# Finer block placement (UNIT 2, SPREAD 20) with the PSUM accumulator banks regrouped by feature half

A Trainium2 kernel in raw Bass, reviewed for correctness before it was run.

## The reference

~~~python
import numpy as np
import jax
import jax.numpy as jnp
def _softmax(x, axis=-1):
    return jax.nn.softmax(x, axis=axis)
def _gelu(x):
    return jax.nn.gelu(x, approximate=True)
def _silu(x):
    return jax.nn.silu(x)
def _sigmoid(x):
    return jax.nn.sigmoid(x)
def _layernorm(x, axis=-1, eps=1e-05):
    m = jnp.mean(x, axis=axis, keepdims=True)
    v = jnp.var(x, axis=axis, keepdims=True)
    return (x - m) / jnp.sqrt(v + eps)
def _scatter_add(tgt, idx, src, axis=0):
    return tgt.at[idx].add(src)
def _segment_sum(src, seg, n):
    return jax.ops.segment_sum(src, seg, n)
kernel_name = 'mk_gnn_ffn_d1_gnn_r16_15f1ed'
def setup_inputs(seed: int=0):
    np.random.seed(seed)
    _w = jnp.asarray
    def _rec_inputs():
        import jax
        import jax.numpy as jnp
        _gk = jax.random.key(seed)
        x = -0.0003713 + 1 * jax.random.normal(jax.random.fold_in(_gk, 1), (3125, 256), jnp.float32)
        src = jax.random.randint(jax.random.fold_in(_gk, 2), (50000,), 0, 3125, jnp.int32)
        dst = jnp.minimum((3125 * jax.random.uniform(jax.random.fold_in(_gk, 3), (50000,)) ** 2.0).astype(jnp.int32), 49999)
        _o = jnp.argsort(dst, stable=True)
        src = src[_o]
        dst = dst[_o]
        return (x, src, dst)
    x, src, dst = _rec_inputs()
    def _L0_gnn_setup():
        import jax, jax.numpy as jnp
        import numpy as np
        N = 3125
        E = 12500
        H = 8
        C = 256
        IN = 256
        NEG_SLOPE = 0.2
        EPS = 1e-16
        key = jax.random.key(seed)
        k1, k2, k3, k4, k5, k6 = jax.random.split(key, 6)
        glorot = lambda k, shape, fan: jax.random.normal(k, shape, jnp.float32) * np.sqrt(2.0 / fan)
        x = jax.random.normal(k1, (N, IN), jnp.float32)
        edge_index = jax.random.randint(k2, (2, E), 0, N, jnp.int32)
        W = glorot(k3, (IN, H * C), IN + H * C)
        att_src = glorot(k4, (H, C), C)
        att_dst = glorot(k5, (H, C), C)
        bias = jnp.zeros((C,), jnp.float32)
        return {'x': x, 'edge_index': edge_index, 'W': W, 'att_src': att_src, 'att_dst': att_dst, 'bias': bias}
    _L0_gnn_all = _L0_gnn_setup()
    _L0_gnn_in = {k: v for k, v in _L0_gnn_all.items() if k in ('W', 'att_src', 'att_dst', 'bias')}
    del _L0_gnn_all
    def _L0_ffn_setup():
        import jax, jax.numpy as jnp
        import numpy as np
        NUM_EXPERTS = 8
        TOP_K = 2
        B, S, D = (8, 512, 256)
        def _moe(tokens, router_w, w1, b1, w2, b2):
            N = tokens.shape[0]
            E = router_w.shape[0]
            logits = tokens.astype(jnp.float32) @ router_w.astype(jnp.float32).T
            probs = jax.nn.softmax(logits, axis=-1)
            rw, re = jax.lax.top_k(probs, TOP_K)
            if TOP_K > 1:
                rw = rw / jnp.maximum(rw.sum(-1, keepdims=True), 1e-12)
            rw = rw.astype(tokens.dtype)
            combine = jnp.zeros((N, E), tokens.dtype).at[jnp.arange(N)[:, None], re].set(rw)
            out = tokens
            for e in range(E):
                h = jax.nn.gelu(tokens @ w1[e] + b1[e], approximate=False)
                y = h @ w2[e] + b2[e]
                out = out + combine[:, e:e + 1] * y
            return out
        key = jax.random.key(seed)
        ks = jax.random.split(key, 4)
        scale = 1.0 / np.sqrt(D).astype(np.float32)
        return {'input_embeddings': jax.random.normal(ks[0], (B, S, D), jnp.float32), 'router_w': jax.random.normal(ks[1], (NUM_EXPERTS, D), jnp.float32) * scale, 'w1': jax.random.normal(ks[2], (NUM_EXPERTS, D, D), jnp.float32) * scale, 'b1': jnp.zeros((NUM_EXPERTS, D), jnp.float32), 'w2': jax.random.normal(ks[3], (NUM_EXPERTS, D, D), jnp.float32) * scale, 'b2': jnp.zeros((NUM_EXPERTS, D), jnp.float32)}
    _L0_ffn_all = _L0_ffn_setup()
    _L0_ffn_in = {k: v for k, v in _L0_ffn_all.items() if k in ('router_w', 'w1', 'b1', 'w2', 'b2')}
    del _L0_ffn_all
    return {'x': x, 'src': src, 'dst': dst, 'L0_gnn_W': _L0_gnn_in['W'], 'L0_gnn_att_src': _L0_gnn_in['att_src'], 'L0_gnn_att_dst': _L0_gnn_in['att_dst'], 'L0_gnn_bias': _L0_gnn_in['bias'], 'L0_ffn_router_w': _L0_ffn_in['router_w'], 'L0_ffn_w1': _L0_ffn_in['w1'], 'L0_ffn_b1': _L0_ffn_in['b1'], 'L0_ffn_w2': _L0_ffn_in['w2'], 'L0_ffn_b2': _L0_ffn_in['b2']}
def reference(x, src, dst, L0_gnn_W, L0_gnn_att_src, L0_gnn_att_dst, L0_gnn_bias, L0_ffn_router_w, L0_ffn_w1, L0_ffn_b1, L0_ffn_w2, L0_ffn_b2):
    import jax
    import jax.numpy as jnp
    def _L0_gnn_ref(x, edge_index, W, att_src, att_dst, bias):
        import jax, jax.numpy as jnp
        import numpy as np
        N = 3125
        E = 12500
        H = 8
        C = 256
        IN = 256
        NEG_SLOPE = 0.2
        EPS = 1e-16
        h = (x @ W).reshape(N, H, C)
        a_src = jnp.einsum('nhc,hc->nh', h, att_src)
        a_dst = jnp.einsum('nhc,hc->nh', h, att_dst)
        src, dst = (edge_index[0], edge_index[1])
        e = jax.nn.leaky_relu(a_src[src] + a_dst[dst], NEG_SLOPE)
        m = jax.ops.segment_max(e, dst, num_segments=N)
        e = jnp.exp(e - m[dst])
        denom = jax.ops.segment_sum(e, dst, num_segments=N)
        alpha = e / (denom[dst] + EPS)
        msg = h[src] * alpha[:, :, None]
        out = jax.ops.segment_sum(msg, dst, num_segments=N)
        return out.mean(axis=1) + bias
    def _L0_ffn_ref(input_embeddings, router_w, w1, b1, w2, b2):
        import jax, jax.numpy as jnp
        import numpy as np
        NUM_EXPERTS = 8
        TOP_K = 2
        B, S, D = (8, 512, 256)
        def _moe(tokens, router_w, w1, b1, w2, b2):
            N = tokens.shape[0]
            E = router_w.shape[0]
            logits = tokens.astype(jnp.float32) @ router_w.astype(jnp.float32).T
            probs = jax.nn.softmax(logits, axis=-1)
            rw, re = jax.lax.top_k(probs, TOP_K)
            if TOP_K > 1:
                rw = rw / jnp.maximum(rw.sum(-1, keepdims=True), 1e-12)
            rw = rw.astype(tokens.dtype)
            combine = jnp.zeros((N, E), tokens.dtype).at[jnp.arange(N)[:, None], re].set(rw)
            out = tokens
            for e in range(E):
                h = jax.nn.gelu(tokens @ w1[e] + b1[e], approximate=False)
                y = h @ w2[e] + b2[e]
                out = out + combine[:, e:e + 1] * y
            return out
        b, s, d = input_embeddings.shape
        tokens = input_embeddings.reshape(b * s, d)
        return _moe(tokens, router_w, w1, b1, w2, b2).reshape(b, s, d)
    edge_index = jnp.stack([src, dst])
    x = x + _L0_gnn_ref(_layernorm(x, axis=-1), edge_index, L0_gnn_W, L0_gnn_att_src, L0_gnn_att_dst, L0_gnn_bias)
    x = x + _L0_ffn_ref(_layernorm(x, axis=-1)[None], L0_ffn_router_w, L0_ffn_w1, L0_ffn_b1, L0_ffn_w2, L0_ffn_b2)[0]
    return x
_drawn_inputs = setup_inputs
def setup_inputs(seed=0):
    import zlib
    import numpy as np
    out = dict(_drawn_inputs(seed))
    spreads = {'L0_gnn_bias': (0.0, 0.1), 'L0_ffn_b1': (0.0, 0.327), 'L0_ffn_b2': (0.0, 0.1)}
    factors = {'L0_gnn_att_dst': 3.394}
    for name, (base, spread) in spreads.items():
        noise = np.random.default_rng([zlib.crc32(name.encode()), seed]).standard_normal(out[name].shape)
        drawn = base * np.exp(spread * noise) if base else spread * noise
        out[name] = jnp.asarray(drawn.astype(out[name].dtype))
    for name, factor in factors.items():
        out[name] = (out[name] * factor).astype(out[name].dtype)
    return out
~~~

## The kernel before

This version passed the check below.

Parts that the change does not touch are left out, as marked.

~~~python
from contextlib import ExitStack
import concourse.bass as bass
from concourse import mybir
F32 = mybir.dt.float32
I32 = mybir.dt.int32
U32 = mybir.dt.uint32
U8 = mybir.dt.uint8
ALU = mybir.AluOpType
ACT = mybir.ActivationFunctionType
AX_X = mybir.AxisListType.X
P = 128
BIG = 1e30
LN_EPS = 1e-5
SOFTMAX_EPS = 1e-16
NEG_SLOPE = 0.2
RSQRT_MAGIC = float(0x5F3759DF)
NEWTON_STEPS = 3
STAGE2_LINKS = 8
INV_SQRT_LINKS = 4 + 3 * NEWTON_STEPS
CHUNKS = 16
HOME = 32
UNIT = 4
SPREAD = 22
OVER = SPREAD - UNIT
SLOTS = HOME + OVER
HOMES = P // HOME
G_RING = 16
HALF = 8
A_RING = 8
GROUP = 4
ACC_RING = 4
SCORE_LAG = 2
UNROLL = 5
def gat_moe_kernel(nc, x, src, dst, W, att_src, att_dst, gnn_bias, router_w, w1, b1, w2, b2, out):
    N, D = x.shape
    E = src.shape[0]
    H, C = att_src.shape
    NX = router_w.shape[0]
    TILES = -(-N // P)
    FULL = N // P
    LAST = N - FULL * P
    EC = E // CHUNKS
    BLK = P - 3
    KB = EC // BLK
    NB = E // BLK
    NS = TILES * HOMES
    assert EC * CHUNKS == E and KB * BLK == EC and H * CHUNKS == P and D == 2 * P
    assert D == 2 * P and C == D and NB % G_RING == 0 and TILES % UNROLL == 0 and KB % UNROLL == 0
    assert TILES % 2 == 1 and HOMES == ACC_RING and NS <= P and SLOTS * H <= 512 and HOME == 32
    BANK = 512 // (UNIT * H)
    MAX_PLACE = (ACC_RING - 1) * 2 * BANK + HOME // UNIT - 1
    assert MAX_PLACE < 128 and UNIT == 4 and BANK == 16
    ROW = D + H
    node_table = nc.dram_tensor("node_table", [TILES * P, ROW], F32).ap()
    edge_rows = nc.dram_tensor("edge_rows", [CHUNKS, KB, P, D], F32).ap()
    agg_table = nc.dram_tensor("agg_table", [TILES, P, 2 * H * P], F32).ap()
    with ExitStack() as ctx:
        def sb(name, shape, dt=F32):
            return ctx.enter_context(nc.sbuf_tensor(name, shape, dt))
        def sem(name):
            return ctx.enter_context(nc.semaphore(name))
        x_all = sb("x_all", [P, TILES, D])
        W_sb = sb("W_sb", [P, 2, H * C])
        expert_w = sb("expert_w", [P, 2, NX * 2 * D])
        w1_sb = expert_w[:, 0, :].rearrange("p (e k n) -> p e k n", e=NX, k=2)
        w2_sb = expert_w[:, 1, :].rearrange("p (e k n) -> p e k n", e=NX, k=2)
        lo_hot = expert_w[0:BLK, 0, 0:HALF * P].rearrange("p (c n) -> p c n", n=P)
# ... lines 68 to 81 left out
        node_ids = sb("node_ids", [P, TILES * P])
        ident = sb("ident", [P, P])
        first_i = sb("first_i", [1, NB], I32)
        last_i = sb("last_i", [1, NB], I32)
        place = sb("place", [1, NB], I32)
        places = sb("places", [1, NB], U8)
        home = sb("home", [1, NB], I32)
        home_f = sb("home_f", [1, NB])
        extras = sb("extras", [1, NB], I32)
# ... lines 91 to 105 left out
        expert_ids_i = sb("expert_ids_i", [P, NX], I32)
        zeros = sb("zeros", [P, 1])
        chain_rows = sb("chain_rows", [1, 4 * P + 4])
        SC = EC + 2
# ... lines 110 to 119 left out
        o = TILES * D
        row_tmp = stage1[0:1, o:o + NB].bitcast(I32)
        first_f = stage1[0:1, o + NB:o + 2 * NB]
        last_home_f = stage1[0:1, o + 2 * NB:o + 3 * NB]
        extra_sum = stage1[0:1, o + 3 * NB:o + 4 * NB + 1]
        extra_f = chain_rows[0:1, 0:NB]
        buf_E = work[:, 0:EC]
        buf_keep = work[:, SC:SC + EC + 1]
        buf_reset = work[:, 2 * SC:2 * SC + EC + 1]
# ... lines 129 to 135 left out
        o = 0
        spread = work[0:BLK, o:o + A_RING * SPREAD * H].rearrange("p (s n) -> p s n", s=A_RING)
        o += A_RING * SPREAD * H
        extra = work[0:BLK, o:o + 2 * HOME * H].rearrange("p (s n) -> p s n", s=2)
        o += 2 * HOME * H
        h_sb = [work[:, o + j * D:o + (j + 1) * D].rearrange("p (k n) -> p k n", k=2) for j in range(3)]
        assert o + 3 * D <= SC
        o = SC
        rows = work[:, o:o + G_RING * D].rearrange("p (s d) -> p s d", s=G_RING)
        o += G_RING * D
        assert o <= 3 * SC
        o = 3 * SC
        stage = [work[:, o + j * 2 * H * P:o + (j + 1) * 2 * H * P].rearrange("p (m n) -> p m n", n=P)
                 for j in range(2)]
        o += 4 * H * P
        aggt = [work[:, a:a + 2 * H * P].rearrange("p (m n) -> p m n", n=P) for a in (SC + G_RING * D, o)]
        assert SC + G_RING * D + 2 * H * P <= 3 * SC and o + 2 * H * P <= 5 * SC
        stats = sb("stats", [P, TILES, 6])
        mean = sb("mean", [P, TILES])
# ... lines 155 to 158 left out
        xnT = [ring1[:, j * D:(j + 1) * D] for j in range(UNROLL)]
        carry = ring1[:, 0:4 * HOME * H].rearrange("p (s k d h) -> p s k d h", s=2, k=2, h=H)
        o1 = 4 * HOME * H
        hot = ring1[0:BLK, o1:o1 + G_RING * SPREAD].rearrange("p (s d) -> p s d", s=G_RING)
        o1 += G_RING * SPREAD
        extra_hot = ring1[0:BLK, o1:o1 + HOME].unsqueeze(1)
        o1 += HOME
        tT = [ring1[:, o1 + j * D:o1 + (j + 1) * D].rearrange("p (k n) -> p k n", k=2) for j in range(2)]
        assert o1 + 2 * D + P <= 2 * UNROLL * D
        score_all = sb("score_all", [P, TILES, 2 * H])
        idx_stage = [sb(f"idx_stage{j}", [P, HALF], I32) for j in range(2)]
        edge_e = sb("edge_e", [BLK, P])
        edge_z = sb("edge_z", [BLK, HALF, H])
        score_d = [sb(f"score_d{j}", [BLK, HALF, H]) for j in range(2)]
        cols = sb("cols", [P, 8])
        y1 = [sb(f"y1_{j}", [P, D]) for j in range(2)]
        tn = [sb(f"tn{j}", [P, D]) for j in range(2)]
        res = [sb(f"res{j}", [P, D]) for j in range(2)]
        comb = [sb(f"comb{j}", [P, NX]) for j in range(2)]
        small = [sb(f"small{j}", [P, 80]) for j in range(2)]
        top_idx = [sb(f"top_idx{j}", [P, 8], U32) for j in range(2)]
        combT = ring1[0:NX, 2 * UNROLL * D - P:]
        banks = ctx.enter_context(nc.psum_tensor("banks", [P, 8, 512], F32))
        bank = [banks[:, j, :] for j in range(8)]
        h_bank = [bank[2], bank[3], bank[5]]
        y_bank = [bank[6], bank[7], bank[4]]
        sums = banks[:, :, :].rearrange("p (r k) (d h) -> p r k d h", k=2, h=H)
        columns = banks[:, :, :].rearrange("p b n -> p (b n)")
        in_x, in_edges, in_att, in_W, in_weights, in_small, in_scan = (
            sem("in_x"), sem("in_edges"), sem("in_att"), sem("in_W"), sem("in_weights"), sem("in_small"), sem("in_scan"))
        in_ends = sem("in_ends")
        dve_chain, pool_chain, act_chain = sem("dve_chain"), sem("pool_chain"), sem("act_chain")
        dve_mark, pool_mark = sem("dve_mark"), sem("pool_mark")
        consts_ready = sem("consts_ready")
        x_pad = sem("x_pad")
        edges_ready = sem("edges_ready")
        edgesT_done, idx_ready = sem("edgesT_done"), sem("idx_ready")
        va_ready = sem("va_ready")
        xn_ready, xnT_done, xnT_ready, score_done, score_copied = (
            sem("xn_ready"), sem("xnT_done"), sem("xnT_ready"), sem("score_done"), sem("score_copied"))
        xn_stored = sem("xn_stored")
        tables_stored = sem("tables_stored")
# ... lines 201 to 219 left out
        summed0, summed1 = sem("summed0"), sem("summed1")
        acc_free, acc_free2 = sem("acc_free"), sem("acc_free2")
        stage_out = [sem(f"stage_out{j}") for j in range(2)]
        bias_added = sem("bias_added")
# ... lines 224 to 233 left out
        def _(sp):
            sp.dma_start(edges_i[0:CHUNKS, :], src.rearrange("(c j) -> c j", c=CHUNKS)).then_inc(in_edges, 16)
            sp.dma_start(edges_i[CHUNKS:, :], scan_dst).then_inc(in_edges, 16)
            for row, at in ((first_i, 0), (last_i, BLK - 1)):
                sp.dma_start(row[:, :], dst.rearrange("(a b j) -> a b j", a=1, j=BLK)[:, :, at],
                             allow_slow_non_contiguous=True).then_inc(in_ends, 16)
            sp.wait_ge(x_pad, 1)
# ... lines 241 to 312 left out
        def _(pool):
# ... lines 314 to 328 left out
            HALF_IDS = TILES * P // 2
# ... lines 330 to 370 left out
            def spread_blocks(b, slot, blocks):
                at = pool.value_load(home[0:1, bass.ds(b + (blocks - 1), 1)], min_val=0, max_val=NS - 1)
                pool.wait_ge(alpha_ready, KB)
                pool.wait_ge(block_done, b + (blocks + G_RING - A_RING))
                pool.wait_ge(acc_free, at + 1)
                pool.wait_ge(acc_free2, at + 1)
                pool.wait_ge(hot_ready, b + blocks)
                to = slot % A_RING
                pool.tensor_tensor(
                    spread[:, to:to + blocks, :].rearrange("p s (d h) -> p s d h", h=H),
                    hot[:, slot:slot + blocks, :].unsqueeze(3).to_broadcast([BLK, blocks, SPREAD, H]),
                    alphas(b, blocks, SPREAD), ALU.mult).then_inc(spread_ready, blocks)
                return at
            with pool.Fori(0, NB // G_RING) as i:
# ... lines 385 to 389 left out
                with pool.Else():
                    for slot in range(G_RING):
# ... lines 392 to 396 left out
                        with pool.If(more > 0):
                            with pool.Fori(0, more) as d:
# ... lines 399 to 410 left out
                                pool.wait_ge(extra_hot_ready, n + 1)
                                pool.wait_ge(acc_free, at + d + 1)
                                pool.wait_ge(acc_free2, at + d + 1)
                                pool.tensor_tensor(
                                    extra[:, bass.ds(n % 2, 1), :].rearrange("p o (d h) -> p o d h", h=H),
                                    extra_hot.unsqueeze(3).to_broadcast([BLK, 1, HOME, H]),
                                    alphas(b, 1, HOME), ALU.mult).then_inc(extra_ready, 1)
        @block.tensor
        def _(pe):
# ... lines 420 to 425 left out
            for n in range(TILES + SCORE_LAG):
# ... lines 427 to 431 left out
                if n < TILES:
                    pe.wait_ge(xn_ready, n + 1)
                    if n >= UNROLL:
                        pe.wait_ge(score_copied, n + 1 - UNROLL)
                    pe.transpose(bank[2 + n % UNROLL][:, 0:P], xn[:, n, 0:P], ident[:, :])
                    pe.transpose(bank[2 + n % UNROLL][:, P:D], xn[:, n, P:D], ident[:, :]).then_inc(xnT_done, 1)
                s = n - SCORE_LAG
                if s == 0:
# ... lines 440 to 446 left out
            pe.wait_ge(step_cols_ready, 1)
            pe.transpose(bank[1][0:1, 0:P], step_cols[:, 0:1], ident[:, :]).then_inc(step_row_done, 1)
            pe.wait_ge(steps_ready, 1)
            pe.wait_ge(score_copied, TILES)
            def turn_lo(j, n):
                pe.wait_ge(lo_ready, n + 1)
                pe.wait_ge(loT_ready, n)
                for c in range(HALF):
                    m = pe.transpose(bank[c // 4][:, (c % 4) * P:(c % 4) * P + BLK], lo_hot[:, c, :], ident[0:BLK, 0:BLK])
                m.then_inc(loT_done, 1)
            def pick_lo(j, n):
# ... lines 458 to 466 left out
            with pe.Fori(0, KB) as k:
# ... lines 468 to 470 left out
                pe.wait_ge(edge_ready, k + 1)
                pe.wait_ge(edge_copied, k)
                pe.transpose(bank[7][:, 0:BLK], edge_e[:, :], ident[0:BLK, 0:BLK]).then_inc(edgeT_done, 1)
            for n in range(4):
                pe.wait_ge(col_ready, n + 1)
                pe.transpose(bank[0][0:1, 0:P], cols[:, 0:1], ident[:, :])
                pe.transpose(bank[0][0:1, P:2 * P], cols[:, 1:2], ident[:, :]).then_inc(row_done, 1)
                pe.wait_ge(row_ready, n + 1)
                pe.transpose(bank[1][:, 0:1], chain_rows[0:1, 3 * P + 1 + n % 2:4 * P + 1 + n % 2],
                             ident[0:1, 0:1]).then_inc(col_done, 1)
            for k in range(KB):
                if k % (KB // UNROLL) == 0:
                    pe.wait_ge(alpha_scan, k // (KB // UNROLL) + 1)
                if k >= 4:
                    pe.wait_ge(alpha_ready, k - 3)
                pe.transpose(bank[4 + k % 4][0:BLK, 0:P], buf_E[:, k * BLK:(k + 1) * BLK], ident[:, :])\
                    .then_inc(alphaT_done, 1)
            pe.wait_ge(alpha_ready, KB)
            pe.sem_inc(block_done, G_RING - 1)
            pe.sem_inc(extra_free, 2)
            def add_block(at, slot):
                for k in range(2):
                    m = pe.matmul(columns[:, bass.ds(at * (UNIT * H) + k * 512, SPREAD * H)],
                                  rows[0:BLK, slot, k * P:(k + 1) * P],
                                  spread[:, slot % A_RING, :],
                                  start=False, stop=True, skip_group_check=True)
                    m.then_inc(progress if k else block_done, 1)
            words = places[0:1, :].bitcast(I32)
            with pe.Fori(0, NB // G_RING) as i:
                is_far = pe.value_load(far[0:1, bass.ds(i, 1)], min_val=0, max_val=2 * NS)
                with pe.If(is_far < 1):
                    for g in range(G_RING // GROUP):
                        word = pe.value_load(words[0:1, bass.ds(i * (G_RING // GROUP) + g, 1)], min_val=0, max_val=2 ** 31 - 1)
                        pe.wait_ge(rows_in[g], i * 16 + 16)
                        pe.wait_ge(spread_ready, i * G_RING + ((g + 1) * GROUP + A_RING))
                        for s in range(GROUP):
                            add_block(nc.s_assert_within(
                                (word // 256 ** s) % 128, 0, MAX_PLACE,
                                skip_runtime_bounds_check_because="a byte of places is 32 * (home % 4) + less than 8"),
                                g * GROUP + s)
                with pe.Else():
                    for slot in range(G_RING):
                        b = i * G_RING + slot
                        if slot % GROUP == 0:
                            pe.wait_ge(rows_in[slot // GROUP], i * 16 + 16)
                        at = pe.value_load(place[0:1, bass.ds(b, 1)], min_val=0, max_val=MAX_PLACE)
                        pe.wait_ge(spread_ready, b + (1 + A_RING))
                        add_block(at, slot)
                        more = pe.value_load(extras[0:1, bass.ds(b, 1)], min_val=0, max_val=NS)
                        before = pe.value_load(extra_before[0:1, bass.ds(b, 1)], min_val=0, max_val=NB + NS)
                        start = pe.value_load(home[0:1, bass.ds(b, 1)], min_val=0, max_val=NS - 1)
                        with pe.If(more > 0):
                            with pe.Fori(0, more) as d:
                                n = before + d
                                pe.wait_ge(extra_ready, n + 1)
                                for k in range(2):
                                    m = pe.matmul(banks[:, bass.ds((start + d) % ACC_RING * 2 + k, 1), 0:HOME * H],
                                                  rows[0:BLK, slot, k * P:(k + 1) * P], extra[:, bass.ds(n % 2, 1), :],
                                                  start=False, stop=True, skip_group_check=True)
                                m.then_inc(extra_free, 1)
                                pe.drain().then_inc(progress, 1)
            pe.wait_ge(acc_free, NS + 1)
            pe.wait_ge(acc_free2, NS + 1)
            def project(j, n):
                pe.wait_ge(agg_in[j], (n + 1) * 16)
                for k in range(2):
                    for h in range(H):
                        m = pe.matmul(bank[0][:, 0:C], aggt[j][:, k * H + h, :], W_sb[:, k, h * C:(h + 1) * C],
                                      start=(k == 0 and h == 0), stop=(k == 1 and h == H - 1))
                m.then_inc(proj_done, 1)
            def turn_tn(j, t):
                pe.wait_ge(tn_ready, t + 1)
                for k in range(2):
                    m = pe.transpose(bank[1][:, k * P:(k + 1) * P], tn[j][:, k * P:(k + 1) * P], ident[:, :])
                m.then_inc(tr_done, 1)
            def router(j, t):
                pe.wait_ge(tT_ready, t + 1)
                for k in range(2):
                    m = pe.matmul(bank[1][:, D:D + NX], tT[j][:, k, :], router_sb[:, k, :], start=(k == 0), stop=(k == 1))
                m.then_inc(logit_done, 1)
            def turn_comb(j, t):
                pe.wait_ge(comb_ready, t + 1)
                pe.transpose(bank[1][0:NX, 384:384 + P], comb[j][:, :], ident[:, :]).then_inc(combT_done, 1)
            def bias_mix(t):
                pe.wait_ge(combT_ready, t + 1)
# ... lines 556 to 569 left out
            def tile(j, n, ahead, project_next):
                t = n * 2 + j
                for e in range(NX):
                    if ahead and e == 3:
                        turn_tn(1 - j, t + 1)
                    if e + 2 < NX:
                        up(j, e + 2)
                    if ahead and e == 3:
                        router(1 - j, t + 1)
                    down(j, e, t)
                    if ahead and e == NX - 2:
                        up(1 - j, 0)
                        turn_comb(1 - j, t + 1)
# ... lines 583 to 593 left out
            pe.wait_ge(in_weights, 16 * 2 * NX)
            pe.wait_ge(acc_free, NS + ACC_RING)
            pe.wait_ge(acc_free2, NS + ACC_RING)
            up(0, 0)
            up(0, 1)
# ... lines 599 to 605 left out
        def _(act):
            for n in range(TILES + SCORE_LAG):
                if n < TILES:
                    act.wait_ge(xnT_done, n + 1)
                    act.copy(xnT[n % UNROLL][:, :], bank[2 + n % UNROLL][:, 0:D]).then_inc(xnT_ready, 1)
                s = n - SCORE_LAG
                if s >= 0:
                    act.wait_ge(score_done, s + 1)
                    act.copy(score_all[:, s, :], bank[2 + s % UNROLL][:, D:D + 2 * H]).then_inc(score_copied, 1)
            def copy_lo(j, n):
                act.wait_ge(loT_done, n + 1)
                for q in range(2):
                    c = act.copy(lo_hotT[j][:, q * 4 * BLK:(q + 1) * 4 * BLK].rearrange("p (c n) -> p c n", c=4),
                                 bank[q].rearrange("p (c n) -> p c n", c=4)[:, :, 0:BLK])
                c.then_inc(loT_ready, 1)
            for j in range(2):
                copy_lo(j, j)
            with act.Fori(0, KB) as k:
                for j in range(2):
                    copy_lo(j, k * 2 + (j + 2))
                act.wait_ge(edgeT_done, k + 1)
                act.copy(buf_E[:, bass.ds(k * BLK, BLK)], bank[7][:, 0:BLK]).then_inc(edge_copied, 1)
            for n, piece in enumerate(pieces):
                act.wait_ge(exp_in, n + 1)
                act.activation(buf_E[:, piece], buf_E[:, piece], ACT.Exp).then_inc(exp_out, 1)
            alpha_v = alpha[:, :, :].rearrange("p (c k) h -> p k h c", k=KB)
            for k in range(KB):
                act.wait_ge(alphaT_done, k + 1)
                act.copy(alpha_v[:, k, :, :], bank[4 + k % 4][0:BLK, 0:P].rearrange("p (h c) -> p h c", h=H))\
                    .then_inc(alpha_ready, 1)
            act.wait_ge(acc_free, ACC_RING)
            act.wait_ge(carry_zero, 1)
            def tile_out(j, n):
                for v in range(HOMES):
                    at = (n * 2 + j) * HOMES + v
                    last = act.value_load(steps_to[0:1, bass.ds(at, 1)], min_val=0, max_val=2 * NB + NS)
                    act.wait_ge(progress, last)
                    act.wait_ge(summed1, at)
                    act.copy(carry[:, v % 2, 1, 0:OVER, :], sums[:, v, 1, HOME:SLOTS, :]).then_inc(carried1, 1)
                    act.wait_ge(summed0, at + 1)
                    act.copy(carry[:, v % 2, 0, 0:OVER, :], sums[:, v, 0, HOME:SLOTS, :]).then_inc(carried0, 1)
                    act.wait_ge(carried0, at + 1)
                    act.copy(bank[2 * v][:, 0:SLOTS * H], zeros[:, 0:1].to_broadcast([P, SLOTS * H])).then_inc(acc_free, 1)
                act.wait_ge(summed1, (n * 2 + j) * HOMES + HOMES)
                act.dma_start(agg_table[bass.ds(n * 2 + j, 1), :, :].rearrange("t p n -> (t p) n"),
                              stage[j].rearrange("p m n -> p (m n)")).then_inc(stage_out[j], 16)
            with act.Fori(0, TILES // 2) as i:
                tile_out(0, i)
                tile_out(1, i)
            tile_out(0, TILES // 2)
            act.wait_ge(in_small, 16 * 6)
            def turn(j, t):
                act.wait_ge(tr_done, t + 1)
                act.copy(tT[j][:, :, :], bank[1][:, 0:D].rearrange("p (k n) -> p k n", k=2)).then_inc(tT_ready, 1)
            def route(j, t):
                act.wait_ge(shift_ready, t + 1)
                act.activation(small[j][:, 8:8 + NX], bank[1][:, D:D + NX], ACT.Exp, bias=small[j][:, 0:1],
                               accum_out=small[j][:, 1:2]).then_inc(exp_ready, 1)
            def mix(t):
                act.wait_ge(combT_done, t + 1)
                act.copy(combT[:, :], bank[1][0:NX, 384:384 + P]).then_inc(combT_ready, 1)
            def gelus(e, t):
                act.wait_ge(hT_done, t * NX + (e + 1))
# ... lines 669 to 672 left out
            def tile(j, n, ahead):
                t = n * 2 + j
                for e in range(NX):
                    gelus(e, t)
                    if ahead and e == 3:
                        turn(1 - j, t + 1)
                    if ahead and e == 4:
                        route(1 - j, t + 1)
                if ahead:
# ... lines 682 to 690 left out
        def _(dve):
            count = [0]
            def link(ins):
                count[0] += 1
                ins.then_inc(dve_chain, 1)
                dve.wait_ge(dve_chain, count[0])
            link(dve.memset(zeros[:, :], 0.0))
            def inv_sqrt(chained, y, var, t, half_v):
                chained(dve.tensor_scalar(half_v, var, LN_EPS, None, ALU.add))
                chained(dve.tensor_single_scalar(t.bitcast(I32), half_v.bitcast(I32), 1, op=ALU.arith_shift_right))
                chained(dve.tensor_scalar(y.bitcast(I32), t.bitcast(I32), -1.0, RSQRT_MAGIC, ALU.mult, ALU.add))
                chained(dve.tensor_scalar(half_v, half_v, -0.5, None, ALU.mult))
# ... lines 703 to 717 left out
            dve.sem_inc(idx_ready, 1)
            link(dve.tensor_single_scalar(dst_hi[:, :, :].bitcast(I32), dst_k[:, :, :], 7, op=ALU.arith_shift_right))
            link(dve.tensor_single_scalar(dst_k[:, :, :], dst_k[:, :, :], P - 1, op=ALU.bitwise_and))
            link(dve.tensor_copy(dst_lo[:, :, :], dst_k[:, :, :]))
# ... lines 722 to 740 left out
            for a in range(2):
                for k in range(2):
                    for h in range(H):
                        link(dve.tensor_tensor_reduce(out=att_junk, in0=W_sb[:, k, h * C:(h + 1) * C],
                                                      in1=att_bc[:, a, h * C:(h + 1) * C], scale=1.0, scalar=0.0,
                                                      op0=ALU.mult, op1=ALU.add,
                                                      accum_out=va[:, k, a * H + h:a * H + h + 1]))
            dve.sem_inc(va_ready, 1)
            with dve.Fori(0, TILES // UNROLL) as i:
                for j in range(UNROLL):
                    t = i * UNROLL + j
                    dve.tensor_scalar(xn[:, bass.ds(t, 1), :], x_all[:, bass.ds(t, 1), :], mean[:, bass.ds(t, 1)],
                                      rstd[:, bass.ds(t, 1)], ALU.subtract, ALU.mult).then_inc(xn_ready, 1)
            dve.wait_ge(in_ends, 32)
            link(dve.tensor_single_scalar(row_tmp[:, :], first_i[:, :], ACC_RING * HOME - 1, op=ALU.bitwise_and))
            link(dve.tensor_single_scalar(row_tmp[:, :], row_tmp[:, :], 2, op=ALU.arith_shift_right))
            link(dve.tensor_single_scalar(place[:, :], row_tmp[:, :], (ACC_RING - 1) * (HOME // UNIT), op=ALU.bitwise_and))
            link(dve.scalar_tensor_tensor(place[:, :], place[:, :], float(2 * BANK // (HOME // UNIT) - 1), row_tmp[:, :],
                                          ALU.mult, ALU.add))
            link(dve.tensor_copy(places[:, :], place[:, :]))
            link(dve.tensor_single_scalar(home[:, :], first_i[:, :], 5, op=ALU.arith_shift_right))
            link(dve.tensor_copy(home_f[:, :], home[:, :]))
            link(dve.tensor_single_scalar(row_tmp[:, :], last_i[:, :], 5, op=ALU.arith_shift_right))
            link(dve.tensor_copy(last_home_f[:, :], row_tmp[:, :]))
            link(dve.tensor_single_scalar(row_tmp[:, :], first_i[:, :], -UNIT, op=ALU.bitwise_and))
            link(dve.tensor_copy(first_f[:, :], row_tmp[:, :]))
            link(dve.tensor_copy(extra_f[:, :], last_i[:, :]))
            link(dve.tensor_tensor(extra_f[:, :], extra_f[:, :], first_f[:, :], ALU.subtract))
            link(dve.tensor_scalar(extra_f[:, :], extra_f[:, :], float(SPREAD), None, ALU.is_ge))
            link(dve.tensor_tensor(last_home_f[:, :], last_home_f[:, :], home_f[:, :], ALU.subtract))
            link(dve.scalar_tensor_tensor(extra_f[:, :], last_home_f[:, :], 1.0, extra_f[:, :], ALU.add, ALU.mult))
            link(dve.scalar_tensor_tensor(last_home_f[:, :], extra_f[:, :], -1.0, home_f[:, :], ALU.add, ALU.add))
            dve.sem_inc(home_row_ready, 1)
# ... lines 774 to 778 left out
            link(dve.tensor_tensor(span_f[:, :], homes_g[:, :, GROUP - 1], homes_g[:, :, 0], ALU.subtract))
            link(dve.tensor_scalar(span_f[:, :], span_f[:, :], float(ACC_RING), None, ALU.is_ge))
            link(dve.tensor_reduce(far_f[:, 0, :], span_f[:, :].rearrange("p (i g) -> p i g", g=G_RING // GROUP), AX_X, ALU.max))
            link(dve.tensor_reduce(far_f[:, 1, :], extra_f[:, :].rearrange("p (i b) -> p i b", b=G_RING), AX_X, ALU.max))
# ... lines 783 to 786 left out
            link(dve.scalar_tensor_tensor(dst_rel[:, :], bank[0][0:BLK, 0:NB], -1.0, dst_f[:, :], ALU.mult, ALU.add))
            link(dve.tensor_scalar(reach_junk[0:BLK, :], dst_rel[:, :], float(SPREAD), None, ALU.is_ge))
            link(dve.scalar_tensor_tensor(dst_far[:, :], dst_f[:, :], 1.0, reach_junk[0:BLK, :], ALU.add, ALU.mult))
            link(dve.tensor_scalar(dst_far[:, :], dst_far[:, :], 1.0, None, ALU.subtract))
# ... lines 791 to 807 left out
            def one_hot_lo(k, j, n):
                dve.wait_ge(loT_done, n)
                dve.tensor_tensor(lo_hot[:, :, :], node_ids[0:BLK, 0:P].unsqueeze(1).to_broadcast([BLK, HALF, P]),
                                  dst_lo[:, bass.ds(k, 1), j * HALF:(j + 1) * HALF].rearrange("p o c -> p (o c)")
                                  .unsqueeze(2).to_broadcast([BLK, HALF, P]), ALU.is_equal).then_inc(lo_ready, 1)
            def pick_hi(k, j, l):
                l(dve.tensor_tensor(hi_hot[:, :, :], node_ids[0:BLK, 0:TILES].unsqueeze(1).to_broadcast([BLK, HALF, TILES]),
                                    dst_hi[:, bass.ds(k, 1), j * HALF:(j + 1) * HALF].rearrange("p o c -> p (o c)")
                                    .unsqueeze(2).to_broadcast([BLK, HALF, TILES]), ALU.is_equal))
                dve.wait_ge(hi_done, k * 2 + (j + 1))
                for q in range(HALF // 2):
# ... lines 819 to 840 left out
            with dve.Fori(0, KB) as k:
                at = [0]
                def link_k(ins):
                    at[0] += 1
                    ins.then_inc(dve_chain, 1)
                    dve.wait_ge(dve_chain, k * STAGE2_LINKS + (base + at[0]))
                one_hot_lo(k + 1, 0, k * 2 + 2)
                pick_hi(k, 1, link_k)
# ... lines 849 to 856 left out
                dve.sem_inc(edge_ready, 1)
                assert at[0] == STAGE2_LINKS
            count[0] += KB * STAGE2_LINKS
            link(dve.tensor_tensor(buf_keep[:, EC:EC + 1], dst_scan[:, EC:EC + 1], dst_scan[:, EC + 1:EC + 2], ALU.is_equal))
# ... lines 861 to 863 left out
            def chained_scan(res_v, data0, data1, all_keep, op0, op1, init, back):
# ... lines 865 to 884 left out
                link(dve.tensor_tensor_scan(r(res_v), r(data0), r(data1), cols[:, 6:7], op0, op1))
            chained_scan(buf_F, buf_reset[:, 0:EC], buf_E, cols[:, 4:5], ALU.add, ALU.max, -BIG, False)
            for j in range(2):
                dve.wait_ge(rows_stored[j], 16 * KB)
            chained_scan(buf_B, buf_reset[:, 1:EC + 1], buf_F, cols[:, 5:6], ALU.add, ALU.max, -BIG, True)
            for piece in pieces:
                dve.tensor_tensor(buf_E[:, piece], buf_E[:, piece], buf_B[:, piece], ALU.subtract).then_inc(exp_in, 1)
            dve.wait_ge(exp_out, UNROLL)
            chained_scan(buf_F, buf_keep[:, 0:EC], buf_E, cols[:, 2:3], ALU.mult, ALU.add, 0.0, False)
            chained_scan(buf_B, buf_keep[:, 1:EC + 1], buf_E, cols[:, 3:4], ALU.mult, ALU.add, 0.0, True)
            dve.sem_inc(scans_done, 1)
            link(dve.tensor_tensor(buf_B, buf_B, buf_E, ALU.subtract))
            link(dve.scalar_tensor_tensor(buf_F, buf_F, SOFTMAX_EPS, buf_B, ALU.add, ALU.add))
            for piece in pieces:
                link(dve.reciprocal(buf_F[:, piece], buf_F[:, piece]))
                dve.tensor_tensor(buf_E[:, piece], buf_E[:, piece], buf_F[:, piece], ALU.mult).then_inc(alpha_scan, 1)
            dve.memset(ring1[:, 0:4 * HOME * H], 0.0).then_inc(carry_zero, 1)
            for r in range(ACC_RING):
                if r == 2:
                    dve.wait_ge(alpha_ready, KB)
                dve.memset(bank[2 * r][:, :], 0.0).then_inc(acc_free, 1)
                dve.memset(bank[2 * r + 1][:, :], 0.0).then_inc(acc_free2, 1)
            def tile_sums(j, n):
                dve.wait_ge(stage_out[j], n * 16)
                for v in range(HOMES):
                    at = (n * 2 + j) * HOMES + v
                    last = dve.value_load(steps_to[0:1, bass.ds(at, 1)], min_val=0, max_val=2 * NB + NS)
                    dve.wait_ge(progress, last)
                    for k, carried, summed in ((0, carried0, summed0), (1, carried1, summed1)):
                        dve.wait_ge(carried, at + k)
                        dve.tensor_tensor(stage[j].rearrange("p (k h) n -> p k n h", k=2)[:, k, v * HOME:(v + 1) * HOME, :],
                                          sums[:, v, k, 0:HOME, :], carry[:, (v + 1) % 2, k, :, :], ALU.add).then_inc(summed, 1)
                    dve.wait_ge(summed1, at + 1)
                    dve.memset(bank[2 * v + 1][:, 0:SLOTS * H], 0.0).then_inc(acc_free2, 1)
            dve.wait_ge(carry_zero, 1)
            with dve.Fori(0, TILES // 2) as i:
                tile_sums(0, i)
                tile_sums(1, i)
            tile_sums(0, TILES // 2)
            dve.sem_inc(y_free, 3)
            dve.wait_ge(bias_added, TILES)
            head_links, route_links, begin_links = 3 + INV_SQRT_LINKS, 11, 2
            per_tile = head_links + route_links + begin_links
            start = count[0]
            def linker(t, at):
                k = [at]
                def link_t(ins, nop_after=False):
                    k[0] += 1
                    ins.then_inc(dve_chain, 1)
# ... lines 934 to 938 left out
            def normalise(j, t):
# ... lines 940 to 947 left out
                dve.tensor_scalar(tn[j][:, :], y1[j][:, :], s[:, 46:47], s[:, 48:49], ALU.subtract, ALU.mult)\
                    .then_inc(tn_ready, 1)
                assert l.count[0] == head_links
            def route(j, t):
                l = linker(t, head_links)
# ... lines 953 to 968 left out
                dve.tensor_tensor(comb[j][:, :], s[:, 50:58], probs, ALU.mult).then_inc(comb_ready, 1)
                assert l.count[0] == head_links + route_links
            def begin(j, t, n):
                l = linker(t, head_links + route_links)
# ... lines 973 to 999 left out
_INS = ['x', 'src', 'dst', 'L0_gnn_W', 'L0_gnn_att_src', 'L0_gnn_att_dst', 'L0_gnn_bias', 'L0_ffn_router_w',
        'L0_ffn_w1', 'L0_ffn_b1', 'L0_ffn_w2', 'L0_ffn_b2']
def kernel(**inputs):
# ... lines 1003 to 1008 left out
    for name in _INS:
        a = _np.ascontiguousarray(inputs[name])
        arrays[f"in_{name}"] = a
        args.append(nc.dram_tensor(f"in_{name}", a.shape, _mybir.dt.from_np(a.dtype), kind="ExternalInput").ap())
    args.append(nc.dram_tensor("out_0", inputs['x'].shape, _mybir.dt.float32, kind="ExternalOutput").ap())
# ... lines 1014 to 1017 left out
~~~

## The change

Each 125-edge block scatters into a window of destination columns that starts at the block's first node rounded down to UNIT. Halving UNIT from 4 to 2 lets the window shrink from 22 to 20 columns with the same guaranteed reach, so the Pool multiply and the accumulating matmuls handle fewer columns. To keep a place below 128, so that four still pack into one word, home r now takes bank r for the first feature half and bank 4 + r for the second. The alpha transposes, the initial clears and PE's hand-over to the projection phase follow the new bank map.

~~~diff
--- before.py
+++ after.py
@@ -18,10 +18,10 @@
 STAGE2_LINKS = 8
 INV_SQRT_LINKS = 4 + 3 * NEWTON_STEPS
 CHUNKS = 16
 HOME = 32
-UNIT = 4
-SPREAD = 22
+UNIT = 2
+SPREAD = 20
 OVER = SPREAD - UNIT
 SLOTS = HOME + OVER
 HOMES = P // HOME
 G_RING = 16
@@ -47,10 +47,10 @@
     assert EC * CHUNKS == E and KB * BLK == EC and H * CHUNKS == P and D == 2 * P
     assert D == 2 * P and C == D and NB % G_RING == 0 and TILES % UNROLL == 0 and KB % UNROLL == 0
     assert TILES % 2 == 1 and HOMES == ACC_RING and NS <= P and SLOTS * H <= 512 and HOME == 32
     BANK = 512 // (UNIT * H)
-    MAX_PLACE = (ACC_RING - 1) * 2 * BANK + HOME // UNIT - 1
-    assert MAX_PLACE < 128 and UNIT == 4 and BANK == 16
+    MAX_PLACE = (ACC_RING - 1) * BANK + HOME // UNIT - 1
+    assert MAX_PLACE < 128 and UNIT == 2 and BANK == 32
     ROW = D + H
     node_table = nc.dram_tensor("node_table", [TILES * P, ROW], F32).ap()
     edge_rows = nc.dram_tensor("edge_rows", [CHUNKS, KB, P, D], F32).ap()
     agg_table = nc.dram_tensor("agg_table", [TILES, P, 2 * H * P], F32).ap()
@@ -179,11 +179,12 @@
         top_idx = [sb(f"top_idx{j}", [P, 8], U32) for j in range(2)]
         combT = ring1[0:NX, 2 * UNROLL * D - P:]
         banks = ctx.enter_context(nc.psum_tensor("banks", [P, 8, 512], F32))
         bank = [banks[:, j, :] for j in range(8)]
+        alpha_bank = [bank[2], bank[3], bank[6], bank[7]]
         h_bank = [bank[2], bank[3], bank[5]]
         y_bank = [bank[6], bank[7], bank[4]]
-        sums = banks[:, :, :].rearrange("p (r k) (d h) -> p r k d h", k=2, h=H)
+        sums = banks[:, :, :].rearrange("p (k r) (d h) -> p r k d h", k=2, h=H)
         columns = banks[:, :, :].rearrange("p b n -> p (b n)")
         in_x, in_edges, in_att, in_W, in_weights, in_small, in_scan = (
             sem("in_x"), sem("in_edges"), sem("in_att"), sem("in_W"), sem("in_weights"), sem("in_small"), sem("in_scan"))
         in_ends = sem("in_ends")
@@ -482,16 +483,16 @@
                 if k % (KB // UNROLL) == 0:
                     pe.wait_ge(alpha_scan, k // (KB // UNROLL) + 1)
                 if k >= 4:
                     pe.wait_ge(alpha_ready, k - 3)
-                pe.transpose(bank[4 + k % 4][0:BLK, 0:P], buf_E[:, k * BLK:(k + 1) * BLK], ident[:, :])\
+                pe.transpose(alpha_bank[k % 4][0:BLK, 0:P], buf_E[:, k * BLK:(k + 1) * BLK], ident[:, :])\
                     .then_inc(alphaT_done, 1)
             pe.wait_ge(alpha_ready, KB)
             pe.sem_inc(block_done, G_RING - 1)
             pe.sem_inc(extra_free, 2)
             def add_block(at, slot):
                 for k in range(2):
-                    m = pe.matmul(columns[:, bass.ds(at * (UNIT * H) + k * 512, SPREAD * H)],
+                    m = pe.matmul(columns[:, bass.ds(at * (UNIT * H) + k * ACC_RING * 512, SPREAD * H)],
                                   rows[0:BLK, slot, k * P:(k + 1) * P],
                                   spread[:, slot % A_RING, :],
                                   start=False, stop=True, skip_group_check=True)
                     m.then_inc(progress if k else block_done, 1)
@@ -505,9 +506,9 @@
                         pe.wait_ge(spread_ready, i * G_RING + ((g + 1) * GROUP + A_RING))
                         for s in range(GROUP):
                             add_block(nc.s_assert_within(
                                 (word // 256 ** s) % 128, 0, MAX_PLACE,
-                                skip_runtime_bounds_check_because="a byte of places is 32 * (home % 4) + less than 8"),
+                                skip_runtime_bounds_check_because="a byte of places is 32 * (home % 4) + less than 16"),
                                 g * GROUP + s)
                 with pe.Else():
                     for slot in range(G_RING):
                         b = i * G_RING + slot
@@ -523,15 +524,14 @@
                             with pe.Fori(0, more) as d:
                                 n = before + d
                                 pe.wait_ge(extra_ready, n + 1)
                                 for k in range(2):
-                                    m = pe.matmul(banks[:, bass.ds((start + d) % ACC_RING * 2 + k, 1), 0:HOME * H],
+                                    m = pe.matmul(banks[:, bass.ds((start + d) % ACC_RING + k * ACC_RING, 1), 0:HOME * H],
                                                   rows[0:BLK, slot, k * P:(k + 1) * P], extra[:, bass.ds(n % 2, 1), :],
                                                   start=False, stop=True, skip_group_check=True)
                                 m.then_inc(extra_free, 1)
                                 pe.drain().then_inc(progress, 1)
-            pe.wait_ge(acc_free, NS + 1)
-            pe.wait_ge(acc_free2, NS + 1)
+            pe.wait_ge(acc_free, NS + 2)
             def project(j, n):
                 pe.wait_ge(agg_in[j], (n + 1) * 16)
                 for k in range(2):
                     for h in range(H):
@@ -630,9 +630,9 @@
                 act.activation(buf_E[:, piece], buf_E[:, piece], ACT.Exp).then_inc(exp_out, 1)
             alpha_v = alpha[:, :, :].rearrange("p (c k) h -> p k h c", k=KB)
             for k in range(KB):
                 act.wait_ge(alphaT_done, k + 1)
-                act.copy(alpha_v[:, k, :, :], bank[4 + k % 4][0:BLK, 0:P].rearrange("p (h c) -> p h c", h=H))\
+                act.copy(alpha_v[:, k, :, :], alpha_bank[k % 4][0:BLK, 0:P].rearrange("p (h c) -> p h c", h=H))\
                     .then_inc(alpha_ready, 1)
             act.wait_ge(acc_free, ACC_RING)
             act.wait_ge(carry_zero, 1)
             def tile_out(j, n):
@@ -644,9 +644,9 @@
                     act.copy(carry[:, v % 2, 1, 0:OVER, :], sums[:, v, 1, HOME:SLOTS, :]).then_inc(carried1, 1)
                     act.wait_ge(summed0, at + 1)
                     act.copy(carry[:, v % 2, 0, 0:OVER, :], sums[:, v, 0, HOME:SLOTS, :]).then_inc(carried0, 1)
                     act.wait_ge(carried0, at + 1)
-                    act.copy(bank[2 * v][:, 0:SLOTS * H], zeros[:, 0:1].to_broadcast([P, SLOTS * H])).then_inc(acc_free, 1)
+                    act.copy(bank[v][:, 0:SLOTS * H], zeros[:, 0:1].to_broadcast([P, SLOTS * H])).then_inc(acc_free, 1)
                 act.wait_ge(summed1, (n * 2 + j) * HOMES + HOMES)
                 act.dma_start(agg_table[bass.ds(n * 2 + j, 1), :, :].rearrange("t p n -> (t p) n"),
                               stage[j].rearrange("p m n -> p (m n)")).then_inc(stage_out[j], 16)
             with act.Fori(0, TILES // 2) as i:
@@ -752,11 +752,11 @@
                     dve.tensor_scalar(xn[:, bass.ds(t, 1), :], x_all[:, bass.ds(t, 1), :], mean[:, bass.ds(t, 1)],
                                       rstd[:, bass.ds(t, 1)], ALU.subtract, ALU.mult).then_inc(xn_ready, 1)
             dve.wait_ge(in_ends, 32)
             link(dve.tensor_single_scalar(row_tmp[:, :], first_i[:, :], ACC_RING * HOME - 1, op=ALU.bitwise_and))
-            link(dve.tensor_single_scalar(row_tmp[:, :], row_tmp[:, :], 2, op=ALU.arith_shift_right))
+            link(dve.tensor_single_scalar(row_tmp[:, :], row_tmp[:, :], 1, op=ALU.arith_shift_right))
             link(dve.tensor_single_scalar(place[:, :], row_tmp[:, :], (ACC_RING - 1) * (HOME // UNIT), op=ALU.bitwise_and))
-            link(dve.scalar_tensor_tensor(place[:, :], place[:, :], float(2 * BANK // (HOME // UNIT) - 1), row_tmp[:, :],
+            link(dve.scalar_tensor_tensor(place[:, :], place[:, :], float(BANK // (HOME // UNIT) - 1), row_tmp[:, :],
                                           ALU.mult, ALU.add))
             link(dve.tensor_copy(places[:, :], place[:, :]))
             link(dve.tensor_single_scalar(home[:, :], first_i[:, :], 5, op=ALU.arith_shift_right))
             link(dve.tensor_copy(home_f[:, :], home[:, :]))
@@ -901,10 +901,10 @@
             dve.memset(ring1[:, 0:4 * HOME * H], 0.0).then_inc(carry_zero, 1)
             for r in range(ACC_RING):
                 if r == 2:
                     dve.wait_ge(alpha_ready, KB)
-                dve.memset(bank[2 * r][:, :], 0.0).then_inc(acc_free, 1)
-                dve.memset(bank[2 * r + 1][:, :], 0.0).then_inc(acc_free2, 1)
+                dve.memset(bank[r][:, :], 0.0).then_inc(acc_free, 1)
+                dve.memset(bank[ACC_RING + r][:, :], 0.0).then_inc(acc_free2, 1)
             def tile_sums(j, n):
                 dve.wait_ge(stage_out[j], n * 16)
                 for v in range(HOMES):
                     at = (n * 2 + j) * HOMES + v
@@ -914,9 +914,9 @@
                         dve.wait_ge(carried, at + k)
                         dve.tensor_tensor(stage[j].rearrange("p (k h) n -> p k n h", k=2)[:, k, v * HOME:(v + 1) * HOME, :],
                                           sums[:, v, k, 0:HOME, :], carry[:, (v + 1) % 2, k, :, :], ALU.add).then_inc(summed, 1)
                     dve.wait_ge(summed1, at + 1)
-                    dve.memset(bank[2 * v + 1][:, 0:SLOTS * H], 0.0).then_inc(acc_free2, 1)
+                    dve.memset(bank[ACC_RING + v][:, 0:SLOTS * H], 0.0).then_inc(acc_free2, 1)
             dve.wait_ge(carry_zero, 1)
             with dve.Fori(0, TILES // 2) as i:
                 tile_sums(0, i)
                 tile_sums(1, i)
~~~

## The check

The check is the build for the chip, then a run in the instruction-level simulator with its race detector on. The run must end, and the outputs must be finite and agree with the reference within bounds. The ways it can end:

A. it passes
B. a data race: two accesses to the same memory (SBUF, PSUM or DRAM) that nothing orders, a PSUM bank conflict among them
C. a semaphore race: a wait that different increments can meet, or an increment or clear that is not ordered with a wait and can change what the wait sees
D. deadlock or hang: instructions wait on each other for ever, whether the build finds the cycle, the simulator stops, or the run times out
E. NaN or inf turns up in an output or on the way
F. wrong values: finite, but they differ from the reference by more than the check allows
G. a read of memory that was never written or still holds another tile's data, or an access out of bounds
H. the build refuses the kernel: no space, an operand or instruction that the hardware rules do not allow, or a check of the builder such as low-precision accumulation
I. the chip stops the program with an error

## The review, before the run

Sizes used: TILES=25, NS=100, NB=400, H=8, BLK=125, KB=25, ACC_RING=4.

**Bank map.** `"p (k r) (d h) -> p r k d h"` puts `sums[:, v, k]` in bank 4k+v. `add_block` writes at `at * 16 + k * 2048`. The extra matmul selects `(start + d) % 4 + k * 4`. ACT clears `bank[v]` and DVE clears `bank[ACC_RING + v]`. All four sites agree.

**Place arithmetic.** `row_tmp = (first & 127) >> 1` lies in 0..63. Masking with 48 leaves 16·(home%4). The factor is `32 // 16 - 1 = 1`, so place = 32·(home%4) + unit, with unit ≤ 15. The maximum is 111, which equals `MAX_PLACE`. The top byte stays below 128, so the packed word is non-negative and `% 128` loses nothing.

**Bounds.** Inside a bank the last column is 15·16 + 160 = 400 = `SLOTS * H`, so no matmul crosses a bank. The per-home clear covers every column a matmul can reach. The largest global column is 1776 + 2048 + 160 = 3984, under 4096.

**Window and carry.** The last start is slot 30, and 30 + 20 = 50 = SLOTS. OVER stays 18, so the carry keeps its shape and its zero tail. `first_f` (mask -2), `dst_rel`, the `is_ge` tests and `hot` share the same constants. A block whose span reaches 20 still takes the extra path. That test can now catch slightly more blocks, but its waits on `acc_free` and `acc_free2` at `at + d + 1` are unchanged.

**Initial clears against the alpha transposes.** DVE clears banks 0 and 4, then 1 and 5, before `dve.wait_ge(alpha_ready, KB)`. It clears 2, 6, 3 and 7 after it. The transposes and their ACT copies use `alpha_bank` = 2, 3, 6, 7, so the early clears touch none of them. Reuse within that ring keeps `alpha_ready, k - 3`.

**Earlier users of banks 4 and 5, now cleared sooner.** ACT's reads of the transposed tiles precede PE's `score_copied, TILES` wait. Later PE work is ordered before DVE by the scans' PE round trips (`row_done`, `col_done`). DVE's own reads are earlier in its stream, and its later `link` waits on `dve_chain` cover them before the clears. Banks 2 and 3, newly used for alpha, are written only after `alpha_scan`, which follows the same chain.

**Steady state.** ACT reads bank 4+v while DVE reads bank v. They swap through `carried1 ≥ at+1` and `summed0 ≥ at+1`. ACT then clears bank v, and DVE clears 4+v after `summed1`. PE meanwhile writes other homes' banks, because Pool holds a block until both free counts reach at+1. The PSUM page of the Trainium skill treats two engines in one bank and quadrant as a collision; no such pair remains.

**Accumulation bits.** Every accumulating matmul has `start=False` onto zeroed memory, which is right whether the written bit is set or clear.

**Hand-over at the end.** This deserves the least trust, because a wait disappears. Projection uses bank 0, and the tn transpose and router use bank 1. Bank 0 is last cleared for home 96 (`acc_free` = 4+97 = 101). Bank 1 is last cleared for home 97 (102 = NS+2). Both are now first-half banks cleared by ACT, so `acc_free` alone covers them, and ACT's clear already waits for DVE's read through `summed0`. Homes 98 and 99 use banks 2, 3, 6 and 7. The FFN banks 2 to 7 still wait for both counters at NS+4 before `up(0, 0)`. Clearing home 97 needs nothing PE does after its block loop, so no cycle forms.

**Semaphores.** `acc_free` gets four DVE increments, and ACT waits for 4 before adding its own, so the writers are ordered. `acc_free2` has one writer. The increment totals are unchanged.

**SBUF.** `spread` (1280 columns) and `hot` (320) shrink, later views move down, and the size asserts hold. Pool writes `spread` over `buf_E` only after `alpha_ready, KB`.

**Residual risk.** Lines left out could still assume the old 2r bank pairing, or the extra path could meet new data. Nothing shown supports either.

Chances: A 91%, B 3%, C 1%, D 1%, E 0.5%, F 2%, G 0.5%, H 0.8%, I 0.2%.
Forecast: A.

## The result

The version passed the check.

## Which parts matter

Each of these was run through the same check:

- the change without its part at lines 527 to 533 (from `m = pe.matmul(banks[:, bass.ds((start + d) % ACC_RING * 2 + k, 1), 0:H`) of the kernel before: passed the check
- the change without its part at lines 634 to 648 (from `act.copy(alpha_v[:, k, :, :], bank[4 + k % 4][0:BLK, 0:P].rearrange("p`) of the kernel before: failed with a data race ("PsumBankConflict: PSUM bank conflict (core 0): DVE WRITE(banks) and the earlier Activation READ(banks) both use PSUM bank 4, partitions 0-31, and nothing orders them: the earlier instruction is Activation instruction #201 and engine DVE is only synchronized with Activation instructions through #184. Two engines may not access one 2048-byte PSUM bank within the same 32-partition quadrant at the same time, reads included and whether or not their bytes overlap (here partitions 0-124 on Activation and 0-127 on DVE): the bank is one single-ported RAM per part")
- the change without its part at lines 756 to 918 (from `link(dve.tensor_single_scalar(row_tmp[:, :], row_tmp[:, :], 2, op=ALU.`) of the kernel before: failed with a data race ("PsumBankConflict: PSUM bank conflict (core 0): DVE WRITE(banks) and the earlier PE WRITE(banks) both use PSUM bank 2, partitions 0-31, and nothing orders them: the earlier instruction is PE instruction #1015 and engine DVE is only synchronized with PE instructions through #998. Two engines may not access one 2048-byte PSUM bank within the same 32-partition quadrant at the same time, reads included and whether or not their bytes overlap (here partitions 0-124 on PE and 0-127 on DVE): the bank is one single-ported RAM per partition and the hardware does no")

## Why

The version passed. Three runs, each with one part left out, show which of those parts the pass depends on.

**Alpha transposes against the first clears.** This is the tightest coupling.
- DVE runs `dve.memset(bank[r][:, :], 0.0)` and `dve.memset(bank[ACC_RING + r][:, :], 0.0)`. At r = 0 and 1 that is banks 0, 4, 1 and 5, all before `dve.wait_ge(alpha_ready, KB)`. At r = 2 and 3 it is banks 2, 6, 3 and 7, after it.
- PE's transposes and ACT's copies use `alpha_bank = [bank[2], bank[3], bank[6], bank[7]]`. These are exactly the banks cleared behind the wait.
- With ACT's part left out, the copies go back to `bank[4 + k % 4]`. The run fails with DVE writing and Activation reading bank 4, on partitions 0-127 and 0-124. The 125 partitions match the alpha copy, and the write matches the early clear at r = 0.
- With DVE's part left out, the clears go back to `bank[2 * r]`. At r = 1 this reaches bank 2 before the wait. The run fails with DVE and PE both writing bank 2, PE on partitions 0-124.

**Steady state.**
- `"p (k r) (d h) -> p r k d h"` puts half k of home r in bank 4k + r. The block matmul adds `k * ACC_RING * 512`, which is four banks.
- DVE reads bank v while ACT reads bank 4 + v. They swap banks through `summed0` ≥ at + 1 and `carried1` ≥ at + 1.
- ACT then clears bank v, and DVE clears bank 4 + v after `summed1`. Pool's waits on `acc_free` and `acc_free2` at `at + 1` keep PE out until both clears are done.
- Both failing runs also undid one of these steady-state clears, but each stopped at the alpha banks first. They say nothing about the clears on their own.

**Place arithmetic.**
- `row_tmp` is 0..63 and the mask is 48, so the masked value is 16·(home % 4). The factor is `32 // 16 - 1 = 1`, so place is 32·(home % 4) plus at most 15, and never more than 111.
- The old factor form would give 3 under UNIT 2. With the new shift kept, places would then reach 207, past the `% 128` in PE's unpacking. That line belongs to the DVE part, whose run stopped earlier, so its own effect was not run.
- The last window starts at slot 30 and ends at slot 50, which is column 400 of 512. No window crosses a bank.

**Hand-over.**
- Bank 0 is last cleared at `acc_free` = 4 + 97 = 101, and bank 1 at 102, which is `NS + 2`.
- The first run left out both the extra matmul's new bank and this wait, and it passed. So the check does not need `NS + 2` in place of the two old waits.
- The printed lines give a reason. `turn_tn` waits for `tn_ready`, which DVE raises after all its `tile_sums`. For home 98 DVE waits for `carried1` ≥ 99, and ACT issues that copy after its clear for home 97.

**What is not settled.** In the same run the extra matmul kept `(start + d) % ACC_RING * 2 + k`, which names the wrong bank for most homes and halves. The likeliest reading is that the check's data has no block that reaches the extra path. The new expression agrees with the map by reading; no run above shows it executing. Which earlier users of banks 4 and 5 rely on left-out lines is also open, beyond the fact that the full version raised no conflict.

## On a chip

The PSUM page of the Trainium skill says on trn2 that accumulating onto zeroed memory with no first-matmul flag on any matmul gives the right sum whatever the written-bits hold, and that a bank collision raises an error. The ordering above rests on the code and the simulator's detector. The extra path, apparently idle here, and any speed gain are left open; no chip run is shown.

## The review in hindsight

The forecast was right. The step that the two failing runs bear on is "The transposes and their ACT copies use `alpha_bank` = 2, 3, 6, 7, so the early clears touch none of them". Both failing runs broke that pairing, on bank 4 and on bank 2.

The review ranked the risk differently: it gave the hand-over wait the least trust. Its counts there, 101 and 102, were correct. The run without that part still passed, so the new wait value is not what carries the result. Following `turn_tn` back through `tn_ready` to DVE's wait on `carried1` would have shown a second ordering for bank 1.

The review counted the extra matmul among sites that agree, which holds by reading. It noted that a block whose span reaches 20 still takes the extra path and named new data there as a residual risk, but did not ask whether the check's data executes it. The first run suggests that it does not, so the pass says little about that line.

## What to carry to other kernels

When accumulators move to other PSUM banks, list every earlier phase that uses those banks and check on which side of its wait each first clear falls. Here two engines' parts had to change together with the transposes, and leaving out either one gave a bank conflict. A pass does not vouch for a branch that the data may not enter: the extra matmul's old bank index also passed, so such a line has to be checked by reading. A wait can also be covered by a longer chain of semaphores, so trace that chain before calling the wait essential.
